# Four-layer graph network with mixture-of-experts, iterated and hyperbolic blocks over 2,708 nodes

A Trainium2 kernel in Tile, and a series of changes to it. Each change is traced through the code, then its result is given.

The node features stay in SBUF as `X`, 22 tiles of 128 rows, and each phase before `l3_ffn` adds its result to them; `l3_ffn` writes the sum to `out`. `layernorm` normalises row tiles on VectorE, TensorE transposes them through PSUM, and `aggregate` streams adjacency chunks by DMA and accumulates their products in `psA`. The expert phases run matmuls with activations on ScalarE and add weighted results, while `l3_ffn` scatters tokens to DRAM slots and gathers the outputs back. `l2_ffn` iterates 30 times over 11 row pairs as a software pipeline: one tick runs each stage on a different step, and `st` carries a step's value from one stage to the next. Tiles come from tagged pools with fixed slot counts, and the order between engines follows from reads and writes of those tiles.

## The inputs

The reference program's inputs, by name, type and shape:

~~~text
x: float32 [2708, 256]
adj: float32 [2708, 2708]
L0_gnn_W: float32 [256, 256]
L0_gnn_bias: float32 [256]
L0_gnn_b: float32 [1]
L0_ffn_gamma: float32 [256]
L0_ffn_beta: float32 [256]
L0_ffn_Wr: float32 [256, 8]
L0_ffn_br: float32 [8]
L0_ffn_W1: float32 [8, 256, 512]
L0_ffn_b1: float32 [8, 512]
L0_ffn_W2: float32 [8, 512, 256]
L0_ffn_b2: float32 [8, 256]
L1_gnn_W: float32 [256, 256]
L1_gnn_B: float32 [256]
L1_ffn_router_w1: float32 [256, 128]
L1_ffn_router_b1: float32 [128]
L1_ffn_router_w2: float32 [128, 6]
L1_ffn_router_b2: float32 [6]
L1_ffn_expert_w1: float32 [6, 256, 256]
L1_ffn_expert_b1: float32 [6, 256]
L1_ffn_expert_w2: float32 [6, 256, 256]
L1_ffn_expert_b2: float32 [6, 256]
L1_ffn_expert_w3: float32 [6, 256, 256]
L1_ffn_expert_b3: float32 [6, 256]
L2_gnn_W: float32 [256]
L2_ffn_ln_w: float32 [256]
L2_ffn_ln_b: float32 [256]
L2_ffn_W: float32 [256, 256]
L2_ffn_b: float32 [256]
L3_gnn_weight: float32 [256, 256]
L3_gnn_bias: float32 [256]
L3_ffn_gate_w: float32 [256, 8]
L3_ffn_gate_b: float32 [8]
L3_ffn_w1: float32 [8, 256, 1024]
L3_ffn_b1: float32 [8, 1024]
L3_ffn_w2: float32 [8, 1024, 256]
L3_ffn_b2: float32 [8, 256]
~~~

## The kernel

This version passes the check below.

~~~python
from contextlib import ExitStack
import numpy as np
import concourse.bass as bass
import concourse.tile as tile
from concourse import mybir
from concourse._compat import with_exitstack
from concourse.masks import make_identity
F32 = mybir.dt.float32
I32 = mybir.dt.int32
U8 = mybir.dt.uint8
AF = mybir.ActivationFunctionType
ALU = mybir.AluOpType
AX = mybir.AxisListType
P = 128
N = 2708
D = 256
KD = D // P
NT = -(-N // P)
NP = NT * P
TB = 512
NB = -(-N // TB)
JC = NT // 2
EPS = 1e-5
FMAX = float(np.finfo(np.float32).max)
BALL = float(np.float32(1.0 - 1e-5))
ATCLIP = float(np.float32(1.0 - 1e-7))
MINN = 1e-15
def rows(t):
    return min(P, N - t * P)
class Net:
    def __init__(self, ctx, tc, a):
        self.tc, self.nc, self.a = tc, tc.nc, a
        nc = self.nc
        psum = bass.MemoryType.PSUM
        pool = lambda name, bufs, **kw: ctx.enter_context(tc.tile_pool(name=name, bufs=bufs, **kw))
        self.const = pool("const", 1)
        self.big = pool("big", 1)
        self.adjp = pool("adjp", 4)
        self.tmp = pool("tmp", 3)
        self.two = pool("two", 11)
        self.wp = pool("wp", 2)
        self.hp = pool("hp", 2)
        self.small = pool("small", 1)
        self.psA = pool("psA", 4, space=psum)
        self.psB = pool("psB", 4, space=psum)
        self.dram = pool("dram", 1, space=bass.MemoryType.DRAM)
        self.X = self.big.tile([P, NT, D], F32, tag="X", name="X")
        nc.gpsimd.memset(self.X[:, NT - 1, :], 0.0)
        for t0, t1 in ((0, 4), (4, 8), (8, 12), (12, 17), (17, 21)):
            nc.sync.dma_start(
                self.X[:, t0:t1, :], a["x"][t0 * P : t1 * P, :].rearrange("(t p) d -> p t d", p=P)
            )
        nc.sync.dma_start(self.X[: rows(NT - 1), NT - 1, :], a["x"][(NT - 1) * P :, :])
        self.ident = self.const.tile([P, P], F32, name="ident")
        make_identity(nc, self.ident)
        self.mhalf = self.const.tile([P, NT], F32, name="mhalf")
        nc.gpsimd.memset(self.mhalf, -0.5)
        self.phalf = self.const.tile([P, NT], F32, name="phalf")
        nc.gpsimd.memset(self.phalf, 0.5)
        self.ones = self.const.tile([P, P], F32, name="ones")
        nc.gpsimd.memset(self.ones, 1.0)
        self.mone = self.const.tile([P, 1], F32, name="mone")
        nc.gpsimd.memset(self.mone, -1.0)
        self.tiny = self.const.tile([P, 1], F32, name="tiny")
        nc.gpsimd.memset(self.tiny, 1e-18)
    def bcast(self, name, n, tag=None, pool=None, row=0):
        src = self.a[name]
        pool = pool or self.const
        t = pool.tile([P, n], F32, name="bc_" + name, tag=tag or "bc_" + name)
        self.nc.sync.dma_start(
            t, bass.AP(tensor=src.tensor, offset=src.offset + row * n, ap=[[0, P], [1, n]])
        )
        return t
    def cols(self, name, k):
        t = self.const.tile([P, k], F32, name="co_" + name, tag="co_" + name)
        self.nc.sync.dma_start(t, self.a[name])
        return t
    def mat(self, src, k, n, tag, pool=None):
        t = (pool or self.wp).tile([P, k, n], F32, name=tag, tag=tag, bufs=3 if tag in ("w1", "w2") else 2)
        self.nc.sync.dma_start(t, src.rearrange("(k p) n -> p k n", p=P))
        return t
    def pair(self, name, shape=(2, D), parts=P):
        t = self.two.tile([P, 2 * D], F32, name=name, tag="two")
        t = t[:parts, : int(np.prod(shape))]
        return t if len(shape) == 1 else t.rearrange("p (a b) -> p a b", b=shape[1])
    def col(self, name, k=NT):
        return self.small.tile([P, k], F32, name=name, tag=name)
    def pow(self, out, base, half):
        k = base.shape[1]
        self.nc.gpsimd.tensor_tensor(out, base, half[:, :k], op=ALU.pow)
    def tt(self, out, a, b, op):
        self.nc.vector.tensor_tensor(out, a, b, op=op)
    def ts(self, out, a, s1, op0, s2=None, op1=None):
        if op1 is None:
            self.nc.vector.tensor_scalar(out, a, s1, None, op0=op0)
        else:
            self.nc.vector.tensor_scalar(out, a, s1, s2, op0=op0, op1=op1)
    def moments(self, mv, g0, g1):
        nc = self.nc
        for t in range(g0, g1):
            p = rows(t)
            st = self.tmp.tile([P, 6], F32, name="bst", tag="bst", bufs=4)
            nc.vector.bn_stats(st[:p], self.X[:p, t, :])
            nc.vector.bn_aggr(mv[:p, t, :], st[:p])
    def layernorm(self, scale_of, sink=None, into=None):
        nc = self.nc
        mv = self.small.tile([P, NT, 2], F32, name="mv", tag="mv")
        nc.gpsimd.memset(mv[:, NT - 1, :], 1.0)
        sc = self.col("lnscale")
        for g0 in range(0, NT, 4):
            g1 = min(NT, g0 + 4)
            self.moments(mv, g0, g1)
            scale_of(sc[:, g0:g1], mv[:, g0:g1, 1], g0, g1)
            for t0 in range(g0, g1, 2):
                z = self.pair("z") if into is None else into[:, t0 : t0 + 2, :]
                for j in range(2):
                    t = t0 + j
                    self.ts(z[:, j, :], self.X[:, t, :], mv[:, t, 0:1], ALU.subtract,
                            sc[:, t : t + 1], ALU.mult)
                if sink is not None:
                    sink(t0, z)
        return mv, sc
    def rstd(self, out, var, g0, g1):
        ve = self.tmp.tile([P, g1 - g0], F32, name="ve", tag="ve")
        self.ts(ve, var, EPS, ALU.add)
        self.pow(out, ve, self.mhalf)
    def transpose_into(self, ZT, gamma=None, beta=None):
        nc = self.nc
        def sink(t0, z):
            ps = self.psB.tile([P, KD, 2 * P], F32, name="psT", tag="psB")
            for c in range(KD):
                for j in range(2):
                    nc.tensor.transpose(
                        ps[:, c, j * P : (j + 1) * P], z[:, j, c * P : (c + 1) * P], self.ident
                    )
            out = ZT[:, :, t0 * P : (t0 + 2) * P]
            if gamma is None:
                nc.scalar.copy(out, ps)
            else:
                for c in range(KD):
                    nc.scalar.activation(out[:, c, :], ps[:, c, :], AF.Identity,
                                         bias=beta[:, c : c + 1], scale=gamma[:, c : c + 1])
        return sink
    def zt(self):
        return self.big.tile([P, KD, NP], F32, name="ZT", tag="ZT")
    def token_matmul(self, ZT, W, t, n, m=P):
        ps = self.psB.tile([P, n], F32, name="psM", tag="psB")
        for c in range(KD):
            self.nc.tensor.matmul(ps[:m], lhsT=ZT[:, c, t * P : t * P + m], rhs=W[:, c, :],
                                  start=(c == 0), stop=(c == KD - 1))
        return ps
    def chunk_dma(self, b, j0, move):
        i0, n = b * TB, min(TB, N - b * TB)
        rect = lambda m, j, k: m[j * P : min(N, (j + k) * P), i0 : i0 + n]
        if rows(j0 + 1) == P:
            move(lambda m: rect(m, j0, 2).rearrange("(k p) i -> p k i", p=P), lambda t: t[:, :, :n])
        else:
            p = rows(j0 + 1)
            move(lambda m: rect(m, j0, 1), lambda t: t[:, 0, :n])
            move(lambda m: rect(m, j0 + 1, 1), lambda t: t[:p, 1, :n])
    def adj_chunks(self, b, src):
        for jc in range(JC):
            t = self.adjp.tile([P, 2, TB], F32, name="adj", tag="adj")
            j0 = 2 * jc
            self.chunk_dma(b, j0, lambda m, c: self.nc.sync.dma_start(c(t), m(src)))
            p = rows(j0 + 1)
            parts = [(P, 0, 2)] if p == P else [(P, 0, 1), (p, 1, 2)]
            yield j0, t, parts
    def aggregate(self, weights, R, w, done, src=None):
        nc = self.nc
        def products(acc, subs, j0, wt):
            for k in range(2):
                jt = j0 + k
                pj = rows(jt)
                for s, ps in enumerate(subs):
                    nc.tensor.matmul(acc[s][:ps, :w], lhsT=wt[:pj, k, s * P : s * P + ps],
                                     rhs=R[:pj, jt, :w], start=(jt == 0), stop=(jt == NT - 1))
        for b in range(NB):
            n = min(TB, N - b * TB)
            subs = [min(P, n - s) for s in range(0, n, P)]
            acc = [self.psA.tile([P, TB], F32, name="acc", tag="psA") for _ in subs]
            held = None
            for j0, at, parts in self.adj_chunks(b, self.a["adjT"] if src is None else src):
                wt = weights(b, j0, at, parts, n)
                if held is not None:
                    products(acc, subs, *held)
                held = (j0, wt)
            products(acc, subs, *held)
            for s, ps in enumerate(subs):
                done(b * (TB // P) + s, ps, acc[s])
    def ramp(self, E):
        r = self.const.tile([P, E], F32, name=f"rev{E}", tag=f"rev{E}")
        self.nc.gpsimd.iota(r, pattern=[[-1, E]], base=E, channel_multiplier=0,
                            allow_small_or_imprecise_dtypes=True)
        return r
    def rt(self, name, E):
        return self.small.tile([P, NT, E], F32, name=name, tag=name, bufs=1, padded_shape=[P, NT, 8])
    def each(self, c, E):
        return c.unsqueeze(2).to_broadcast([P, NT, E])
    def first_max(self, l, E, rev, m, oh, at=None):
        nc = self.nc
        nc.vector.tensor_reduce(m, l, AX.X, ALU.max)
        eq = self.rt("fm_eq", E)
        self.tt(eq, l, self.each(m, E), ALU.is_equal)
        self.tt(eq, eq, rev.unsqueeze(1).to_broadcast([P, NT, E]), ALU.mult)
        at = self.col("fm_at") if at is None else at
        nc.vector.tensor_reduce(at, eq, AX.X, ALU.max)
        self.tt(oh, eq, self.each(at, E), ALU.is_equal)
    def top2(self, l, E):
        nc = self.nc
        rev = self.ramp(E)
        m1, m2 = self.col("m1"), self.col("m2")
        o1, o2, l2 = self.rt("o1", E), self.rt("o2", E), self.rt("l2", E)
        self.first_max(l, E, rev, m1, o1)
        self.ts(l2, o1, -1.0, ALU.mult, 1.0, ALU.add)
        self.tt(l2, l2, l, ALU.mult)
        nc.vector.scalar_tensor_tensor(l2, o1, -3e38, l2, op0=ALU.mult, op1=ALU.add)
        self.first_max(l2, E, rev, m2, o2)
        w1, w2 = self.col("w1"), self.col("w2")
        self.tt(m2, m2, m1, ALU.subtract)
        nc.scalar.activation(w2, m2, AF.Exp)
        self.ts(w1, w2, 1.0, ALU.add)
        nc.vector.reciprocal(w1, w1)
        self.tt(w2, w2, w1, ALU.mult)
        wf = self.rt("wf", E)
        self.tt(o1, o1, self.each(w1, E), ALU.mult)
        self.tt(o2, o2, self.each(w2, E), ALU.mult)
        self.tt(wf, o1, o2, ALU.add)
        return wf
    def softmax(self, l, E):
        nc = self.nc
        m, s = self.col("sm_m"), self.col("sm_s")
        nc.vector.tensor_reduce(m, l, AX.X, ALU.max)
        self.tt(l, l, self.each(m, E), ALU.subtract)
        nc.scalar.activation(l, l, AF.Exp)
        nc.vector.tensor_reduce(s, l, AX.X, ALU.add)
        nc.vector.reciprocal(s, s)
        self.tt(l, l, self.each(s, E), ALU.mult)
    def logits(self, lhs, rhs, bias, E):
        nc = self.nc
        ps = self.psB.tile([P, NT, E], F32, name="psL", tag="psB")
        for t in range(NT):
            chunks = lhs(t)
            for c, x in enumerate(chunks):
                nc.tensor.matmul(ps[:, t, :], lhsT=x, rhs=rhs[c], start=(c == 0),
                                 stop=(c == len(chunks) - 1))
        l = self.rt("logits", E)
        self.tt(l, ps, bias.unsqueeze(1).to_broadcast([P, NT, E]), ALU.add)
        return l
    def add_weighted_bias(self, wf, name, E):
        nc = self.nc
        b = self.wp.tile([E, D], F32, name="wb", tag="wb", padded_shape=[8, D])
        nc.sync.dma_start(b, self.a[name])
        for t0 in range(0, NT, 4):
            k = min(4, NT - t0)
            ps = self.psB.tile([E, 4, P], F32, name="psW", tag="psB")
            for j in range(k):
                nc.tensor.transpose(ps[:, j, :], wf[:, t0 + j, :], self.ident)
            wT = self.pair("wT", (4, P), E)
            nc.scalar.copy(wT[:, :k], ps[:, :k])
            for j in range(k):
                py = self.psA.tile([P, D], F32, name="psY", tag="psA")
                nc.tensor.matmul(py, lhsT=wT[:, j, :], rhs=b, start=True, stop=True)
                self.tt(self.X[:, t0 + j, :], py, self.X[:, t0 + j, :], ALU.add)
    def blocks(self):
        for b in range(0, NT, 4):
            yield b, min(4, NT - b)
    def hidden(self, W, src, kc, nh, n, func, bias, tag, k0=0):
        nc = self.nc
        h = self.hp.tile([P, nh, n], F32, name=tag, tag=tag,
                         padded_shape=[P, 4 if tag == "hA" else 2, TB], bufs=2 if tag == "hA" else 3)
        for f in range(nh):
            ps = self.psB.tile([P, n], F32, name="psH", tag="psB")
            for c in range(kc):
                nc.tensor.matmul(ps, lhsT=W[:, c, f * P : (f + 1) * P], rhs=src(c), start=(c == 0),
                                 stop=(c == kc - 1))
            nc.scalar.activation(h[:, f, :], ps, func, bias=bias[:, k0 + f : k0 + f + 1])
        return h
    def add_expert(self, h, nh, W, b0, k, wf, e):
        nc = self.nc
        for j in range(k):
            t = b0 + j
            py = self.psA.tile([P, D], F32, name="psY", tag="psA")
            for f in range(nh):
                nc.tensor.matmul(py, lhsT=h[:, f, j * P : (j + 1) * P], rhs=W[:, f, :],
                                 start=(f == 0), stop=(f == nh - 1))
            nc.vector.scalar_tensor_tensor(self.X[:, t, :], py, wf[:, t, e : e + 1],
                                           self.X[:, t, :], op0=ALU.mult, op1=ALU.add)
    def l0_gnn(self):
        nc, a = self.nc, self.a
        WT = self.mat(a["L0_gnn_WT"], KD, D, "w3")
        bias = self.bcast("L0_gnn_bias", D, tag="rowbc")
        b8 = self.bcast("L0_gnn_b", 1)
        nc.vector.tensor_scalar(b8, b8, 0.125, None, op0=ALU.mult)
        ZT = self.zt()
        yn = self.col("yn")
        def unit(out, var, g0, g1):
            k = g1 - g0
            dv = self.tmp.tile([P, k], F32, name="dv", tag="dv")
            rs = self.tmp.tile([P, k], F32, name="rs", tag="rs")
            self.ts(dv, var, float(D), ALU.mult)
            self.pow(out, dv, self.mhalf)
            self.rstd(rs, var, g0, g1)
            self.pow(dv, dv, self.phalf)
            self.tt(yn[:, g0:g1], dv, rs, ALU.mult)
        self.layernorm(unit, self.transpose_into(ZT))
        R = self.big.tile([P, NT, D + 1], F32, name="R0", tag="R")
        nc.gpsimd.memset(R[:, :, D : D + 1], 1.0)
        for t in range(NT):
            p = rows(t)
            ps = self.token_matmul(ZT, WT, t, D, p)
            nc.vector.scalar_tensor_tensor(R[:p, t, :D], ps[:p], yn[:p, t : t + 1], bias[:p],
                                           op0=ALU.mult, op1=ALU.add)
        self.inv = self.dram.tile([N, N], F32, name="inv")
        def reciprocals(b, j0, at, parts, n):
            v = self.tmp.tile([P, 2, TB], F32, name="inv", tag="ea", bufs=5)
            for p, k0, k1 in parts:
                o, r = v[:p, k0:k1, :n], at[:p, k0:k1, :n]
                nc.vector.scalar_tensor_tensor(o, r, 1.0, r, op0=ALU.is_lt, op1=ALU.mult)
                nc.scalar.activation(o, o, AF.Identity, bias=self.tiny[:p])
                nc.vector.reciprocal(o, o)
            self.chunk_dma(b, j0, lambda m, c: nc.sync.dma_start(m(self.inv), c(v)))
        def weights(b, j0, at, parts, n):
            e = self.tmp.tile([P, 2, TB], F32, name="e", tag="ea", bufs=5)
            for k in range(2):
                p = rows(j0 + k)
                j = (j0 + k) * P
                ps = self.psB.tile([P, TB], F32, name="psS", tag="psB")
                for c in range(KD):
                    nc.tensor.matmul(ps[:p, :n], lhsT=ZT[:, c, j : j + p],
                                     rhs=ZT[:, c, b * TB : b * TB + n], start=(c == 0),
                                     stop=(c == KD - 1))
                nc.scalar.activation(e[:p, k, :n], ps[:p, :n], AF.Tanh, scale=b8[:p])
            for p, k0, k1 in parts:
                v = e[:p, k0:k1, :n]
                nc.scalar.activation(v, v, AF.Exp, scale=8.0)
                nc.gpsimd.tensor_tensor(v, v, at[:p, k0:k1, :n], op=ALU.mult)
            reciprocals(b, j0, at, parts, n)
            return e
        def done(t, p, acc):
            r = self.tmp.tile([P, 1], F32, name="rden", tag="rden")
            nc.vector.reciprocal(r[:p], acc[:p, D : D + 1])
            nc.vector.scalar_tensor_tensor(self.X[:p, t, :], acc[:p, :D], r[:p], self.X[:p, t, :],
                                           op0=ALU.mult, op1=ALU.add)
        self.aggregate(weights, R, D + 1, done)
    def l0_ffn(self):
        nc, a = self.nc, self.a
        E, H = 8, 512
        NH = H // P
        gamma, beta = self.cols("L0_ffn_gamma", KD), self.cols("L0_ffn_beta", KD)
        b1 = self.cols("L0_ffn_b1", E * NH)
        Wr = self.mat(a["L0_ffn_Wr"], KD, E, "wr")
        br = self.bcast("L0_ffn_br", E)
        ZT = self.zt()
        def twice(out, var, g0, g1):
            k = g1 - g0
            r1 = self.tmp.tile([P, k], F32, name="r1", tag="dv")
            v2 = self.tmp.tile([P, k], F32, name="v2", tag="rs")
            r2 = self.tmp.tile([P, k], F32, name="r2", tag="r2")
            self.rstd(r1, var, g0, g1)
            self.tt(v2, r1, r1, ALU.mult)
            self.tt(v2, v2, var, ALU.mult)
            self.rstd(r2, v2, g0, g1)
            self.tt(out, r1, r2, ALU.mult)
        self.layernorm(twice, self.transpose_into(ZT, gamma, beta))
        l = self.logits(lambda t: [ZT[:, c, t * P : (t + 1) * P] for c in range(KD)],
                        [Wr[:, c, :] for c in range(KD)], br, E)
        wf = self.top2(l, E)
        self.add_weighted_bias(wf, "L0_ffn_b2", E)
        for e in range(E):
            W1 = self.mat(a["L0_ffn_W1"][e], KD, H, "w1")
            W2 = self.mat(a["L0_ffn_W2"][e], NH, D, "w2")
            for b0, k in self.blocks():
                src = lambda c: ZT[:, c, b0 * P : (b0 + k) * P]
                h = self.hidden(W1, src, KD, NH, k * P, AF.Gelu, b1, "hA", e * NH)
                self.add_expert(h, NH, W2, b0, k, wf, e)
    def l1_gnn(self):
        nc, a = self.nc, self.a
        W = self.mat(a["L1_gnn_W"], KD, D, "w3")
        bias = self.bcast("L1_gnn_B", D, tag="rowbc")
        ZT = self.zt()
        self.layernorm(self.rstd, self.transpose_into(ZT))
        R = self.big.tile([P, NT, D], F32, name="R1", tag="R")
        for t in range(NT):
            p = rows(t)
            ps = self.token_matmul(ZT, W, t, D, p)
            self.tt(R[:p, t, :], ps[:p], bias[:p], ALU.add)
        def weights(b, j0, at, parts, n):
            for p, k0, k1 in parts:
                v = at[:p, k0:k1, :n]
                nc.scalar.activation(v, v, AF.Square, bias=self.mone[:p])
                nc.scalar.activation(v, v, AF.Exp, scale=-2.0)
            return at
        self.aggregate(weights, R, D, self.add_to_x, self.inv)
    def add_to_x(self, t, p, acc):
        self.tt(self.X[:p, t, :], acc[:p, :D], self.X[:p, t, :], ALU.add)
    def l1_ffn(self):
        nc, a = self.nc, self.a
        E, H = 6, 256
        NH = H // P
        rb1 = self.cols("L1_ffn_router_b1", 1)
        b1, b2 = self.cols("L1_ffn_expert_b1", E * NH), self.cols("L1_ffn_expert_b2", E * NH)
        rw1 = self.mat(a["L1_ffn_router_w1"], KD, P, "wr1")
        rw2 = self.mat(a["L1_ffn_router_w2"], 1, E, "wr")
        rb2 = self.bcast("L1_ffn_router_b2", E)
        ZT = self.zt()
        self.layernorm(self.rstd, self.transpose_into(ZT))
        rh = {}
        def lhs(t):
            b0 = t - t % 4
            if b0 not in rh:
                k = min(4, NT - b0)
                rh[b0] = self.hidden(rw1, lambda c: ZT[:, c, b0 * P : (b0 + k) * P], KD, 1, k * P,
                                     AF.Relu, rb1, "hA")
            return [rh[b0][:, 0, (t - b0) * P : (t - b0 + 1) * P]]
        l = self.logits(lhs, [rw2[:, 0, :]], rb2, E)
        self.softmax(l, E)
        wf = self.top2(l, E)
        self.add_weighted_bias(wf, "L1_ffn_expert_b3", E)
        for e in range(E):
            W1 = self.mat(a["L1_ffn_expert_w1"][e], KD, H, "w1")
            W2 = self.mat(a["L1_ffn_expert_w2"][e], NH, H, "w2")
            W3 = self.mat(a["L1_ffn_expert_w3"][e], NH, D, "w3")
            for b0, k in self.blocks():
                src = lambda c: ZT[:, c, b0 * P : (b0 + k) * P]
                h1 = self.hidden(W1, src, KD, NH, k * P, AF.Relu, b1, "hA", e * NH)
                h2 = self.hidden(W2, lambda c: h1[:, c, :], NH, NH, k * P, AF.Relu, b2, "hB", e * NH)
                self.add_expert(h2, NH, W3, b0, k, wf, e)
    def l2_gnn(self):
        nc = self.nc
        w = self.bcast("L2_gnn_W", D, tag="rowbc")
        R = self.big.tile([P, NT, D], F32, name="R2", tag="R")
        def sink(t0, z):
            nc.gpsimd.tensor_tensor(R[:, t0 : t0 + 2, :], z,
                                    w.unsqueeze(1).to_broadcast([P, 2, D]), op=ALU.mult)
        self.layernorm(self.rstd, sink)
        self.aggregate(lambda b, j0, at, parts, n: at, R, D, self.add_to_x)
    def l2_ffn(self):
        nc, a = self.nc, self.a
        ITERS = 30
        lw, lb = self.cols("L2_ffn_ln_w", KD), self.cols("L2_ffn_ln_b", KD)
        bias = self.bcast("L2_ffn_b", D, tag="rowbc")
        WT = self.mat(a["L2_ffn_WT"], KD, D, "w3")
        ps = self.psB.tile([P, D], F32, name="psM", tag="psB")
        for c in range(KD):
            lbb = self.pair("lbb", (P,))
            nc.vector.tensor_scalar(lbb, self.ones, lb[:, c : c + 1], None, op0=ALU.mult)
            nc.tensor.matmul(ps, lhsT=lbb, rhs=WT[:, c, :], start=(c == 0), stop=(c == KD - 1))
        self.tt(bias, ps, bias, ALU.add)
        Ww = self.const.tile([P, KD, D], F32, name="Ww", tag="Ww")
        for c in range(KD):
            self.ts(Ww[:, c, :], WT[:, c, :], lw[:, c : c + 1], ALU.mult)
        Hs = self.big.tile([P, NT, D], F32, name="Hs", tag="R")
        self.layernorm(self.rstd, into=Hs)
        G = NT // 2
        st = {}
        hs = lambda s: Hs[:, 2 * (s % G) : 2 * (s % G) + 2, :]
        tiny = lambda name, shape: self.tmp.tile([P, *shape], F32, name=name, tag=name, bufs=4)
        def s_tanh(s):
            th = self.pair("th")
            nc.scalar.activation(th, hs(s), AF.Tanh)
            return th
        def s_silu(s, th):
            nc.vector.scalar_tensor_tensor(th, th, 0.01, hs(s), op0=ALU.mult, op1=ALU.add)
            nc.scalar.activation(th, th, AF.Silu)
            return th
        def s_stats(s, g):
            mv, r = tiny("sc_mv", (2, 2)), tiny("sc_r", (2,))
            for j in range(2):
                bs = tiny("sc_bs", (6,))
                nc.vector.bn_stats(bs, g[:, j, :])
                nc.vector.bn_aggr(mv[:, j, :], bs)
            nc.gpsimd.tensor_scalar(r, mv[:, :, 1], EPS, 1.0, op0=ALU.add, op1=ALU.mult)
            self.pow(r, r, self.mhalf)
            return g, mv, r
        def s_norm(s, gmr):
            g, mv, r = gmr
            m = tiny("sc_m", (2,))
            nc.vector.scalar_tensor_tensor(m, mv[:, :, 0], -1.0, r, op0=ALU.mult, op1=ALU.mult)
            n = self.pair("n")
            nc.scalar.activation(n[:, 0, :], g[:, 0, :], AF.Identity, bias=m[:, 0:1], scale=r[:, 0:1])
            nc.gpsimd.tensor_scalar(n[:, 1, :], g[:, 1, :], r[:, 1:2], m[:, 1:2], op0=ALU.mult,
                                    op1=ALU.add)
            return n
        def s_turn(s, n):
            ps = self.psB.tile([P, KD, 2 * P], F32, name="psT", tag="psB")
            for c in range(KD):
                for j in range(2):
                    nc.tensor.transpose(ps[:, c, j * P : (j + 1) * P], n[:, j, c * P : (c + 1) * P],
                                        self.ident)
            nT = self.pair("nT", (KD, 2 * P))
            nc.scalar.copy(nT, ps)
            return nT
        def s_mix(s, nT):
            ps = self.psA.tile([P, 2, D], F32, name="psN", tag="psA")
            for j in range(2):
                for c in range(KD):
                    nc.tensor.matmul(ps[:, j, :], lhsT=nT[:, c, j * P : (j + 1) * P],
                                     rhs=Ww[:, c, :], start=(c == 0), stop=(c == KD - 1))
            return ps
        def s_bias(s, ps):
            self.tt(hs(s), ps, bias.unsqueeze(1).to_broadcast([P, 2, D]), ALU.add)
        stages = [s_silu, s_stats, s_norm, s_turn, s_mix, s_bias]
        total = ITERS * G
        for tick in range(total + len(stages)):
            for k in (6, 4, 5, 3, 2, 1):
                if 0 <= tick - k < total:
                    st[tick - k] = stages[k - 1](tick - k, st[tick - k])
            if tick < total:
                st[tick] = s_tanh(tick)
        for t0 in range(0, NT, 2):
            self.tt(self.X[:, t0 : t0 + 2, :], Hs[:, t0 : t0 + 2, :], self.X[:, t0 : t0 + 2, :],
                    ALU.add)
    def artanh(self, out, x):
        nc = self.nc
        k = x.shape[1]
        t = lambda name: self.small.tile([P, 2, k], F32, name=name, tag=f"{name}{k}", bufs=1)
        u, w, d, z = t("at_u"), t("at_w"), t("at_d"), t("at_z")
        nc.vector.tensor_copy(u[:, 0, :], x)
        self.ts(u[:, 1, :], x, -1.0, ALU.mult)
        self.ts(w, u, 1.0, ALU.add)
        self.ts(d, w, -1.0, ALU.add)
        self.ts(z, d, 0.0, ALU.is_equal)
        self.tt(d, d, z, ALU.add)
        nc.vector.reciprocal(d, d)
        nc.scalar.activation(w, w, AF.Ln)
        self.tt(w, w, d, ALU.mult)
        self.tt(w, w, z, ALU.add)
        self.tt(w, w, u, ALU.mult)
        self.tt(out, w[:, 0, :], w[:, 1, :], ALU.subtract)
        self.ts(out, out, 0.5, ALU.mult)
    def tanh_over(self, out, n, raw):
        self.ts(n, raw, MINN, ALU.max)
        self.nc.scalar.activation(out, n, AF.Tanh)
        r = self.col("to_r", n.shape[1])
        self.nc.vector.reciprocal(r, n)
        self.tt(out, out, r, ALU.mult)
    def ball(self, f, raw):
        self.ts(f, raw, MINN, ALU.max)
        self.nc.vector.reciprocal(f, f)
        self.ts(f, f, BALL, ALU.mult, 1.0, ALU.min)
    def log_factor(self, out, f, raw):
        k = raw.shape[1]
        n, c = self.col("lf_n", k), self.col("lf_c", k)
        self.tt(n, f, raw, ALU.mult)
        self.ts(n, n, MINN, ALU.max)
        self.ts(c, n, ATCLIP, ALU.min)
        self.artanh(out, c)
        self.nc.vector.reciprocal(n, n)
        self.tt(out, out, n, ALU.mult)
    def zeroed(self, name):
        c = self.col(name)
        self.nc.gpsimd.memset(c, 0.0)
        return c
    def l3_gnn(self):
        nc, a = self.nc, self.a
        WT = self.mat(a["L3_gnn_weightT"], KD, D, "w3")
        hb = self.bcast("L3_gnn_bias", D, tag="rowbc")
        ZT = self.zt()
        mv, sc = self.layernorm(self.rstd, self.transpose_into(ZT))
        c1 = lambda name: self.col(name, 1)
        junk = lambda: self.pair("junk", (D,))
        bs, bn, bu, bf, y2 = c1("h_bs"), c1("h_bn"), c1("h_bu"), c1("h_bf"), c1("h_y2")
        nc.scalar.activation(junk(), hb, AF.Square, accum_out=bs)
        self.pow(bn, bs, self.phalf)
        self.tanh_over(bf, bu, bn)
        self.tt(bn, bn, bf, ALU.mult)
        self.ball(bu, bn)
        self.tt(bf, bf, bu, ALU.mult)
        self.ts(hb, hb, bf, ALU.mult)
        nc.scalar.activation(junk(), hb, AF.Square, accum_out=y2)
        R = self.big.tile([P, NT, D], F32, name="R3", tag="R")
        mm, mh = self.zeroed("h_mm"), self.zeroed("h_mh")
        for t in range(NT):
            p = rows(t)
            ps = self.token_matmul(ZT, WT, t, D, p)
            nc.scalar.copy(R[:p, t, :], ps[:p])
            nc.scalar.activation(junk()[:p], R[:p, t, :], AF.Square, accum_out=mm[:p, t : t + 1])
            nc.vector.scalar_tensor_tensor(junk()[:p], R[:p, t, :], 1.0, hb[:p], op0=ALU.mult,
                                           op1=ALU.mult, accum_out=mh[:p, t : t + 1])
        xn, nm, at, s = self.col("h_xn"), self.col("h_nm"), self.col("h_at"), self.col("h_s")
        n, f, q = self.col("h_n"), self.col("h_f"), self.col("h_q")
        self.ts(xn, mv[:, :, 1], float(D), ALU.mult)
        self.pow(xn, xn, self.phalf)
        self.tt(xn, xn, sc, ALU.mult)
        self.ts(xn, xn, MINN, ALU.max)
        self.ts(q, xn, ATCLIP, ALU.min)
        self.artanh(at, q)
        self.pow(nm, mm, self.phalf)
        self.ts(n, nm, MINN, ALU.max)
        nc.vector.reciprocal(q, xn)
        self.tt(q, q, n, ALU.mult)
        self.tt(q, q, at, ALU.mult)
        nc.scalar.activation(q, q, AF.Tanh)
        nc.vector.reciprocal(s, n)
        self.tt(s, s, q, ALU.mult)
        self.tt(n, s, nm, ALU.mult)
        self.ball(f, n)
        self.tt(s, s, f, ALU.mult)
        x2, xy, ca, cb, den = (self.col(k) for k in ("h_x2", "h_xy", "h_ca", "h_cb", "h_den"))
        self.tt(x2, s, s, ALU.mult)
        self.tt(x2, x2, mm, ALU.mult)
        self.tt(xy, s, mh, ALU.mult)
        self.ts(xy, xy, 2.0, ALU.mult, 1.0, ALU.add)
        nc.vector.scalar_tensor_tensor(den, x2, y2, xy, op0=ALU.mult, op1=ALU.add)
        self.ts(den, den, MINN, ALU.max)
        nc.vector.reciprocal(den, den)
        self.ts(ca, xy, y2, ALU.add)
        self.tt(ca, ca, s, ALU.mult)
        self.tt(ca, ca, den, ALU.mult)
        self.ts(cb, x2, -1.0, ALU.mult, 1.0, ALU.add)
        self.tt(cb, cb, den, ALU.mult)
        hh = self.zeroed("h_hh")
        for t in range(NT):
            p = rows(t)
            j = self.pair("hbs", (D,))
            self.ts(j[:p], hb[:p], cb[:p, t : t + 1], ALU.mult)
            nc.vector.scalar_tensor_tensor(R[:p, t, :], R[:p, t, :], ca[:p, t : t + 1], j[:p],
                                           op0=ALU.mult, op1=ALU.add)
            nc.scalar.activation(junk()[:p], R[:p, t, :], AF.Square, accum_out=hh[:p, t : t + 1])
        self.pow(n, hh, self.phalf)
        self.ball(f, n)
        self.log_factor(q, f, n)
        self.tt(q, q, f, ALU.mult)
        for t in range(NT):
            p = rows(t)
            self.ts(R[:p, t, :], R[:p, t, :], q[:p, t : t + 1], ALU.mult)
        U = self.big.tile([P, NT, D], F32, name="U", tag="ZT")
        us, rs = self.zeroed("h_us"), self.zeroed("h_rs")
        def done(t, p, acc):
            nc.scalar.activation(junk()[:p], acc[:p, :D], AF.Square, accum_out=us[:p, t : t + 1])
            self.ts(U[:p, t, :], acc[:p, :D], 0.0, ALU.max)
            nc.scalar.activation(junk()[:p], U[:p, t, :], AF.Square, accum_out=rs[:p, t : t + 1])
        self.aggregate(lambda b, j0, at_, parts, n_: at_, R, D, done)
        self.pow(nm, us, self.phalf)
        self.tanh_over(s, n, nm)
        self.tt(x2, s, nm, ALU.mult)
        self.ball(f, x2)
        self.log_factor(q, f, x2)
        self.tt(q, q, f, ALU.mult)
        self.tt(q, q, s, ALU.mult)
        self.pow(nm, rs, self.phalf)
        self.tt(nm, nm, q, ALU.mult)
        self.tanh_over(s, n, nm)
        self.tt(x2, s, nm, ALU.mult)
        self.ball(f, x2)
        self.tt(q, q, s, ALU.mult)
        self.tt(q, q, f, ALU.mult)
        for t in range(NT):
            p = rows(t)
            nc.vector.scalar_tensor_tensor(self.X[:p, t, :], U[:p, t, :], q[:p, t : t + 1],
                                           self.X[:p, t, :], op0=ALU.mult, op1=ALU.add)
    def l3_ffn(self, out):
        nc, a, tc = self.nc, self.a, self.tc
        E, H = 8, 1024
        NH = H // P
        HH, NQ = H // 2, NH // 2
        C = -(-5 * N // (4 * E))
        S = C // 4
        assert 4 * S == C and S <= P
        buf = self.dram.tile([E * C + NP, D], F32, name="slots")
        ybuf = self.dram.tile([E * C, D], F32, name="yslots")
        zero = self.tmp.tile([P, 2, TB], F32, name="zero", tag="ea", bufs=5)
        nc.gpsimd.memset(zero, 0.0)
        for e in range(E):
            nc.sync.dma_start(
                buf[e * C : (e + 1) * C, :].rearrange("(k p) d -> p k d", p=S),
                zero[:S].rearrange("p a b -> p (a b)").rearrange("p (k d) -> p k d", d=D),
            )
        b1 = self.cols("L3_ffn_b1", E * NH)
        Wg = self.mat(a["L3_ffn_gate_w"], KD, E, "wr")
        bg = self.bcast("L3_ffn_gate_b", E)
        rev = self.ramp(E)
        ZT = self.zt()
        R = self.big.tile([P, NT, D], F32, name="R4", tag="R")
        self.layernorm(self.rstd, self.transpose_into(ZT), into=R)
        l = self.logits(lambda t: [ZT[:, c, t * P : (t + 1) * P] for c in range(KD)],
                        [Wg[:, c, :] for c in range(KD)], bg, E)
        self.softmax(l, E)
        prb, idx, oh = self.col("g_prb"), self.col("g_idx"), self.rt("o1", E)
        self.first_max(l, E, rev, prb, oh, idx)
        self.ts(idx, idx, -1.0, ALU.mult, float(E), ALU.add)
        tri = self.const.tile([P, P], F32, name="tri", tag="tri")
        nc.gpsimd.affine_select(out=tri, in_=self.ones, pattern=[[1, P]],
                                compare_op=ALU.is_ge, fill=0.0, base=0, channel_multiplier=-1)
        ohf = oh.rearrange("p t e -> p (t e)")
        pc = self.psB.tile([P, NT, E], F32, name="psC", tag="psB")
        nc.tensor.matmul(pc.rearrange("p t e -> p (t e)"), lhsT=tri, rhs=ohf, start=True, stop=True)
        pt = self.psB.tile([P, NT, E], F32, name="psC", tag="psB")
        nc.tensor.matmul(pt.rearrange("p t e -> p (t e)"), lhsT=self.ones, rhs=ohf, start=True,
                         stop=True)
        carry = self.rt("o2", E)
        nc.vector.memset(carry[:, 0, :], 0.0)
        for t in range(1, NT):
            self.tt(carry[:, t, :], pt[:, t - 1, :], carry[:, t - 1, :], ALU.add)
        self.tt(carry, pc, carry, ALU.add)
        self.tt(carry, carry, oh, ALU.mult)
        pos, kept, sl, tr = (self.col(k) for k in ("g_pos", "g_kept", "g_sl", "g_tr"))
        nc.vector.tensor_reduce(pos, carry, AX.X, ALU.add)
        self.ts(kept, pos, float(C), ALU.is_le)
        self.ts(pos, pos, float(C), ALU.min, -1.0, ALU.add)
        nc.vector.scalar_tensor_tensor(pos, idx, float(C), pos, op0=ALU.mult, op1=ALU.add)
        nc.gpsimd.iota(tr, pattern=[[P, NT]], base=E * C, channel_multiplier=1,
                       allow_small_or_imprecise_dtypes=True)
        self.tt(sl, pos, tr, ALU.subtract)
        self.tt(sl, sl, kept, ALU.mult)
        self.tt(sl, sl, tr, ALU.add)
        self.tt(prb, prb, kept, ALU.mult)
        scat, get = [], []
        for t in range(NT):
            p = rows(t)
            si = self.small.tile([P, 1], I32, name="si", tag="si", bufs=NT)
            gi = self.small.tile([P, 1], I32, name="gi", tag="gi", bufs=NT)
            nc.vector.tensor_copy(si, sl[:, t : t + 1])
            nc.vector.tensor_copy(gi, pos[:, t : t + 1])
            get.append(gi)
            w = nc.gpsimd.indirect_dma_start(
                out=buf, out_offset=bass.IndirectOffsetOnAxis(ap=si[:p, :1], axis=0),
                in_=R[:p, t, :], in_offset=None)
            for o in scat:
                tc.declare_no_dep(w.ins, o.ins, reason="each token has a row of its own")
            scat.append(w)
        for e in range(E):
            b2 = self.bcast("L3_ffn_b2", D, tag="b2", pool=self.wp, row=e)
            xb = self.hp.tile([S, 4, D], F32, name="xb", tag="hB", bufs=3)
            slots = lambda t: t[e * C : (e + 1) * C, :].rearrange("(k p) d -> p k d", p=S)
            nc.sync.dma_start(xb, slots(buf))
            xT = self.tmp.tile([P, KD, C], F32, name="xT", tag="ea", bufs=5)
            for c in range(KD):
                ps = self.psB.tile([P, C], F32, name="psT", tag="psB")
                for k in range(4):
                    nc.tensor.transpose(ps[:, k * S : (k + 1) * S], xb[:, k, c * P : (c + 1) * P],
                                        self.ident[:S, :S])
                nc.vector.tensor_copy(xT[:, c, :], ps)
            yb = self.hp.tile([S, 4, D], F32, name="yb", tag="hB", bufs=3)
            py = [self.psA.tile([P, D], F32, name="psY", tag="psA") for _ in range(4)]
            for q in range(2):
                W1 = self.mat(a["L3_ffn_w1"][e][:, q * HH : (q + 1) * HH], KD, HH, "w1")
                W2 = self.mat(a["L3_ffn_w2"][e][q * HH : (q + 1) * HH, :], NQ, D, "w2")
                h = self.hidden(W1, lambda c: xT[:, c, :], KD, NQ, C, AF.Relu, b1, "hA",
                                e * NH + q * NQ)
                for k in range(4):
                    for f in range(NQ):
                        nc.tensor.matmul(py[k][:S], lhsT=h[:, f, k * S : (k + 1) * S],
                                         rhs=W2[:, f, :], start=(q == 0 and f == 0),
                                         stop=(q == 1 and f == NQ - 1))
            for k in range(4):
                self.tt(yb[:, k, :], py[k][:S], b2[:S], ALU.add)
            nc.sync.dma_start(slots(ybuf), yb)
        fix = self.const.tile([P, 3], F32, name="fix", tag="fix")
        for k, v in enumerate((0.0, 1e4, -1e4)):
            nc.gpsimd.memset(fix[:, k : k + 1], v)
        for t in range(NT):
            p = rows(t)
            y = self.pair("y", (D,))
            nc.gpsimd.indirect_dma_start(
                out=y[:p], out_offset=None, in_=ybuf,
                in_offset=bass.IndirectOffsetOnAxis(ap=get[t][:p, :1], axis=0))
            self.ts(y[:p], y[:p], prb[:p, t : t + 1], ALU.mult)
            m = self.tmp.tile([P, 3, D], U8, name="m", tag="m")
            self.tt(m[:p, 0], y[:p], y[:p], ALU.not_equal)
            self.ts(m[:p, 1], y[:p], FMAX, ALU.is_gt)
            self.ts(m[:p, 2], y[:p], -FMAX, ALU.is_lt)
            for k in range(3):
                nc.vector.copy_predicated(y[:p], m[:p, k], fix[:p, k : k + 1].to_broadcast([p, D]))
            self.tt(y[:p], y[:p], self.X[:p, t, :], ALU.add)
            nc.sync.dma_start(out[t * P : t * P + p, :], y[:p])
    def store(self, out):
        for t in range(NT):
            p = rows(t)
            self.nc.sync.dma_start(out[t * P : t * P + p, :], self.X[:p, t, :])
PHASES = ["l0_gnn", "l0_ffn", "l1_gnn", "l1_ffn", "l2_gnn", "l2_ffn", "l3_gnn"]
@with_exitstack
def tile_kernel(ctx: ExitStack, tc: tile.TileContext, ins, out):
    net = Net(ctx, tc, ins)
    for name in PHASES:
        getattr(net, name)()
    net.l3_ffn(out)
def layout(inputs):
    g = {k: np.asarray(v) for k, v in inputs.items()}
    def on_partitions(v):
        return v.reshape(-1, P).T
    moved = {
        "adj": ("adjT", lambda v: v.T),
        "L0_gnn_W": ("L0_gnn_WT", lambda v: v.T),
        "L2_ffn_W": ("L2_ffn_WT", lambda v: v.T),
        "L3_gnn_weight": ("L3_gnn_weightT", lambda v: v.T),
    }
    for k in ("L0_ffn_gamma", "L0_ffn_beta", "L0_ffn_b1", "L1_ffn_router_b1", "L1_ffn_expert_b1",
              "L1_ffn_expert_b2", "L2_ffn_ln_w", "L2_ffn_ln_b", "L3_ffn_b1"):
        moved[k] = (k, on_partitions)
    out = {}
    for k, v in g.items():
        name, how = moved.get(k, (k, lambda x: x))
        out[name] = np.ascontiguousarray(how(v))
    return out
def kernel(**inputs):
    import concourse.bacc as bacc
    from concourse.bass_utils import run_bass_kernel_spmd
    nc = bacc.Bacc("TRN2", target_bir_lowering=False, num_devices=1)
    arrays = {f"in_{k}": v for k, v in layout(inputs).items()}
    ins = {
        k[3:]: nc.dram_tensor(k, v.shape, mybir.dt.from_np(v.dtype), kind="ExternalInput").ap()
        for k, v in arrays.items()
    }
    out = nc.dram_tensor("out_0", (N, D), F32, kind="ExternalOutput").ap()
    with tile.TileContext(nc) as tc:
        tile_kernel(tc, ins, out)
    r = run_bass_kernel_spmd(nc, [arrays], core_ids=[0])
    return r.results[0]["out_0"]
~~~

## The check

Each version is built for the chip and then run in the instruction-level simulator with its race detector on. The run must end, and the outputs must be finite and agree with the reference within bounds. A version can fail by a data race (a PSUM bank conflict among them), a semaphore race, a deadlock, NaN or inf, wrong values, a read of memory that it has not written, or a refusal by the build. The simulator fills memory that was never written with NaN and refuses most reads of bytes that still belong to an earlier tile. Tile gives a tile its slot at its first write; tiles of one tag take their slots in the order in which the code first writes them, while other ready work may be reordered; a deadlock over slots is found when the kernel is built.

## Change 1, to the kernel above

This one passes the check and is taken as given; a later change starts from it.

~~~diff
--- before.py
+++ after.py
@@ -465,7 +465,7 @@
             nc.scalar.activation(th, th, AF.Silu)
             return th
         def s_stats(s, g):
-            mv, r = tiny("sc_mv", (2, 2)), tiny("sc_r", (2,))
+            mv, r, m = tiny("sc_mv", (2, 2)), tiny("sc_r", (2,)), tiny("sc_m", (2,))
             for j in range(2):
                 bs = tiny("sc_bs", (6,))
                 nc.vector.bn_stats(bs, g[:, j, :])
@@ -503,7 +503,7 @@
         stages = [s_silu, s_stats, s_norm, s_turn, s_mix, s_bias]
         total = ITERS * G
         for tick in range(total + len(stages)):
-            for k in (6, 4, 5, 3, 2, 1):
+            for k in range(len(stages), 0, -1):
                 if 0 <= tick - k < total:
                     st[tick - k] = stages[k - 1](tick - k, st[tick - k])
             if tick < total:
~~~

## Change 2, to the kernel above

~~~diff
--- before.py
+++ after.py
@@ -37,7 +37,7 @@
         self.big = pool("big", 1)
         self.adjp = pool("adjp", 4)
         self.tmp = pool("tmp", 3)
-        self.two = pool("two", 11)
+        self.two = pool("two", 12)
         self.wp = pool("wp", 2)
         self.hp = pool("hp", 2)
         self.small = pool("small", 1)
~~~

The change raises the buffer count of the pool `two`, from which `pair` takes all its tiles, from 11 to 12. Two things are to be checked: whether the additional slot of `2 * D` floats per partition fits in SBUF beside the other pools, and whether every reader of a `pair` tile reads only what was written to that tile, whichever slot it occupies.

Per partition, with each tile rounded up to 32 B, `const` takes 5,760 B, `big` 67,680, `adjp` 16,384, `tmp` 23,904, `wp` 34,944, `hp` 28,672 and `small` 10,112, together 187,456 B. `two` takes 12 × 2,048 = 24,576 B, which makes 212,032. The Trainium skill's page "SBUF — State Buffer" leaves about 208 KiB, 212,992 B, of a partition after the DMA scratch. The extra slot fits, with about 960 B to spare by this count.

`z` and `n` have both halves written before they are read, and `th`, `nT` and `lbb` are each written whole by one instruction. `wT` is filled as `wT[:, :k]` and read for `j` below `k`. `hbs` and `y` are written and read on `[:p]` only, which is 20 rows in the last tile. The `junk` tiles are outputs that no instruction reads. No reader depends on what an earlier tile left in a slot, and a first write that could wait for one of 11 slots has 12 to choose from.

Verdict: it passes the check.

Result: the version passed the check.

## Change 3, on top of change 1

~~~diff
--- before.py
+++ after.py
@@ -472,11 +472,10 @@
                 nc.vector.bn_aggr(mv[:, j, :], bs)
             nc.gpsimd.tensor_scalar(r, mv[:, :, 1], EPS, 1.0, op0=ALU.add, op1=ALU.mult)
             self.pow(r, r, self.mhalf)
-            return g, mv, r
-        def s_norm(s, gmr):
-            g, mv, r = gmr
-            m = tiny("sc_m", (2,))
             nc.vector.scalar_tensor_tensor(m, mv[:, :, 0], -1.0, r, op0=ALU.mult, op1=ALU.mult)
+            return g, r, m
+        def s_norm(s, grm):
+            g, r, m = grm
             n = self.pair("n")
             nc.scalar.activation(n[:, 0, :], g[:, 0, :], AF.Identity, bias=m[:, 0:1], scale=r[:, 0:1])
             nc.gpsimd.tensor_scalar(n[:, 1, :], g[:, 1, :], r[:, 1:2], m[:, 1:2], op0=ALU.mult,
~~~

The change moves the computation of `m` from `s_norm` into `s_stats`, which now returns `g, r, m` instead of `g, mv, r`. Two things are to be checked: whether the four slots of `sc_m` and `sc_r` cover their tiles from `s_stats` to the last read in `s_norm`, and whether `m` is computed from the final `r` and the step's own `mv`.

`s_stats` handles step s in tick s+2 and `s_norm` handles it in tick s+3. Within a tick the descending loop runs stage 3 before stage 2, so `s_norm` issues its reads of `r` and `m` for step `tick - 3` before `s_stats` first writes the next step's tiles. In code order the new `sc_r` tile and the new `sc_m` tile are then the ones still to be read. Each tag has four slots, and no write waits for a read that comes after it in the code. `mv` is last read inside `s_stats`.

`bn_aggr` fills `mv[:, 0, :]` and `mv[:, 1, :]`, then `gpsimd.tensor_scalar` writes `r` as variance plus `EPS`, and `self.pow(r, r, self.mhalf)` turns it into the reciprocal root. The `scalar_tensor_tensor` stands after that line and reads `r`, so it depends on the `pow` and gives `m` as minus mean times the final `r`. `mv` is the call's own local. `return g, r, m` matches the unpacking `g, r, m = grm`, and both halves of `n` become `g` times `r` plus `m`.

Verdict: it passes the check.

Result: the version passed the check.

## Change 4, to the kernel above

~~~diff
--- before.py
+++ after.py
@@ -503,7 +503,7 @@
         stages = [s_silu, s_stats, s_norm, s_turn, s_mix, s_bias]
         total = ITERS * G
         for tick in range(total + len(stages)):
-            for k in (6, 4, 5, 3, 2, 1):
+            for k in range(len(stages), 0, -1):
                 if 0 <= tick - k < total:
                     st[tick - k] = stages[k - 1](tick - k, st[tick - k])
             if tick < total:
~~~

The change runs the `l2_ffn` pipeline stages of each tick in the order 6, 5, 4, 3, 2, 1 instead of 6, 4, 5, 3, 2, 1. Two things are to be checked: whether `s_mix` reads an `nT` that `s_turn` has already produced for the same step, and whether the new order of first writes and releases in `two`, `psA` and `psB` lets every tile get a slot.

In one tick stage 5 works on `st[tick - 5]` and stage 4 on `st[tick - 4]`, two different keys. The `nT` under `tick - 5` was stored by `s_turn` in the preceding tick, when that step was at stage 4. `s_mix` therefore reads its own step's finished `nT`, whichever of the two stages stands first in a tick. The 336 ticks carry all 330 steps through stage 6.

The first writes in `two` are `nT`, `n` and `th` in each full tick, in that order. From a `th`'s first write to its last read in `s_norm`, eight other tiles are first written: three in each of two ticks, then `nT` and `n`. At most nine slots are needed of 11. An `nT` now sees only `n` and `th` come before `s_mix` reads it. In `psA`, stage 6 reads the old `psN` before stage 5 writes the next; in `psB`, `s_turn` copies `psT` out in the call that fills it. Both pools have four slots of one 2 KiB bank, so no slot wait closes a circle.

Verdict: it passes the check.

Result: the version passed the check.

## Change 5, on top of change 3

~~~diff
--- before.py
+++ after.py
@@ -446,7 +446,9 @@
             lbb = self.pair("lbb", (P,))
             nc.vector.tensor_scalar(lbb, self.ones, lb[:, c : c + 1], None, op0=ALU.mult)
             nc.tensor.matmul(ps, lhsT=lbb, rhs=WT[:, c, :], start=(c == 0), stop=(c == KD - 1))
-        self.tt(bias, ps, bias, ALU.add)
+        bb = self.const.tile([P, 2, D], F32, name="bb", tag="bb")
+        for j in range(2):
+            self.tt(bb[:, j, :], ps, bias, ALU.add)
         Ww = self.const.tile([P, KD, D], F32, name="Ww", tag="Ww")
         for c in range(KD):
             self.ts(Ww[:, c, :], WT[:, c, :], lw[:, c : c + 1], ALU.mult)
@@ -498,7 +500,7 @@
                                      rhs=Ww[:, c, :], start=(c == 0), stop=(c == KD - 1))
             return ps
         def s_bias(s, ps):
-            self.tt(hs(s), ps, bias.unsqueeze(1).to_broadcast([P, 2, D]), ALU.add)
+            self.tt(hs(s), ps, bb, ALU.add)
         stages = [s_silu, s_stats, s_norm, s_turn, s_mix, s_bias]
         total = ITERS * G
         for tick in range(total + len(stages)):
@@ -746,9 +748,9 @@
             for k in range(4):
                 self.tt(yb[:, k, :], py[k][:S], b2[:S], ALU.add)
             nc.sync.dma_start(slots(ybuf), yb)
-        fix = self.const.tile([P, 3], F32, name="fix", tag="fix")
+        zrow = self.const.tile([P, 3, D], F32, name="fix", tag="fix")
         for k, v in enumerate((0.0, 1e4, -1e4)):
-            nc.gpsimd.memset(fix[:, k : k + 1], v)
+            nc.gpsimd.memset(zrow[:, k, :], v)
         for t in range(NT):
             p = rows(t)
             y = self.pair("y", (D,))
@@ -761,7 +763,7 @@
             self.ts(m[:p, 1], y[:p], FMAX, ALU.is_gt)
             self.ts(m[:p, 2], y[:p], -FMAX, ALU.is_lt)
             for k in range(3):
-                nc.vector.copy_predicated(y[:p], m[:p, k], fix[:p, k : k + 1].to_broadcast([p, D]))
+                nc.vector.copy_predicated(y[:p], m[:p, k], zrow[:p, k])
             self.tt(y[:p], y[:p], self.X[:p, t, :], ALU.add)
             nc.sync.dma_start(out[t * P : t * P + p, :], y[:p])
     def store(self, out):
~~~

The change makes `s_bias` add a full tile `bb` instead of a broadcast `bias`, and `copy_predicated` take rows of a full tile `zrow` instead of broadcast columns of `fix`. Two things are to be checked: whether `bb` and `zrow` fit in SBUF with the other pools, and whether every part of them that is read holds the value the broadcast operand supplied.

`bb` is `[P, 2, D]` in `F32`, 2,048 B per partition, and `zrow` is `[P, 3, D]`, 3,072 B where `fix` took 32 B after rounding. `const` has one buffer per tag, so it grows from 5,760 B to 10,848 B. With `big` 67,680, `adjp` 16,384, `tmp` 23,904, `two` 22,528, `wp` 34,944 and `hp` 28,672, the pools opened before `small` take 204,960 B. The Trainium skill's page "SBUF — State Buffer" puts the usable part of a partition at about 208 KiB, 212,992 B, which leaves no more than 8,032 B. `small` needs 10,112 B: six router tiles of 704 B, `si` and `gi` at 22 × 32 B each, and 4,480 B of columns. It lacks at least 2,080 B.

The values are right: the `j` loop writes `ps` plus `bias` into both halves of `bb`, and each `memset` fills all `D` entries of its `zrow[:, k, :]`. The space decides: the build cannot place pool `small`.

Verdict: the build refuses it.

Result: the version was refused by the build.

~~~text
ValueError: Not enough space for pool "small" with 9.875 kb per partition, max_allocated=0 in MemoryType.SB. There was 7.6875 kb per partition left
  Pool allocated at kernel.py:35
  line 809, in kernel: tile_kernel(tc, ins, out)
~~~
